# A change to a kernel

A Trainium2 kernel in raw Bass. Each change is traced through the code before it is run; then its result is given, and at the end why.

## The kernel

This version passes the check below. Parts that the changes do not touch are left out, as marked.

~~~python
from contextlib import ExitStack
import numpy as np
import concourse.bass as bass
from concourse import mybir
F32 = mybir.dt.float32
BF16 = mybir.dt.bfloat16
I32 = mybir.dt.int32
U32 = mybir.dt.uint32
F32R = mybir.dt.float32r
ACT = mybir.ActivationFunctionType
ALU = mybir.AluOpType
AX = mybir.AxisListType
B, T, D = 2, 2048, 256
NTOK = B * T
P = 128
KT = D // P
CH = 512
TPC = CH // P
NCH = NTOK // CH
CPS = T // CH
NT = NTOK // P
H0, DH = 16, 16
HG = 4
NS = B * H0 // HG
JT = T // P
VW = 32
SPLIT = 3
Q_PARTS = (0, 0, 1, 1, 0, 2)
K_PARTS = (0, 1, 0, 1, 2, 0)
QROWS = DH * len(Q_PARTS)
EPS = 1e-5
MASKED = -1e30
# ... lines 33 to 37 left out
ST = 512
SPT = ST // P
# ... lines 40 to 46 left out
REGION = NTOK + ST
NSLOT = E1 * REGION + ST
ZW = SPT * D
# ... lines 50 to 53 left out
    def __init__(self, engine, sem, start=0):
        self.engine, self.sem, self.start, self.n = engine, sem, start, 0
    def add(self, instruction):
        instruction.then_inc(self.sem, 1)
        self.n += 1
# ... lines 59 to 63 left out
def first(i):
    return isinstance(i, int) and i == 0
def at(i, step, n):
    return slice(i * step, i * step + n) if isinstance(i, int) else bass.ds(i * step, n)
class Mem:
    of_stage, cleared = [], []
    def __init__(self, nc, stack):
        self.nc, self.stack = nc, stack
    def sb(self, name, shape, dt=F32):
        return self.stack.enter_context(self.nc.sbuf_tensor(name, shape, dt))
    def ps(self, name, shape, dt=F32):
        return self.stack.enter_context(self.nc.psum_tensor(name, shape, dt))
    def sem(self, name):
        taken = self.nc.alloc_semaphore(name)
        Mem.of_stage.append(taken)
        return taken
SA, CA, GA, SB_, CB, GB = range(6)
def modulation(nc, a, k):
    with ExitStack() as stack:
        m = Mem(nc, stack)
        wm = m.sb("wm", [P, 2, KT, 6 * D])
        cT = m.sb("cT", [P, 2, KT, B])
# ... lines 86 to 92 stand in the diff
        product, copied, own = m.sem("mod_product"), m.sem("mod_copied"), m.sem("mod_own")
        x_loaded = [m.sem(f"x_loaded{b}") for b in range(B)]
        LOADS = 6
        with nc.Block() as block:
            @block.gpsimd
            def _(pool):
                for b in range(B):
                    pool.dma_start(k.x[:, b * JT:(b + 1) * JT, :],
                                   a["x"][b * T:(b + 1) * T, :].rearrange("(t p) d -> p t d", p=P)).then_inc(x_loaded[b], 16)
            @block.sync
            def _(sp):
                sp.dma_start(cT[:, 0, :, :], a["cT0"]).then_inc(loaded, 16)
                sp.dma_start(cT[:, 1, :, :], a["cT1"]).then_inc(loaded, 16)
# ... lines 106 to 112 stand in the diff
                act.wait_ge(loaded, 16 * LOADS)
                nc.scalar.activation(silu_c[:, :, :, :], cT[:, :, :, :], ACT.Silu).then_inc(c_ready, 1)
                n = 0
                for layer in range(2):
                    for b in range(B):
                        for half in range(3):
                            act.wait_ge(product, n + 1)
                            nc.scalar.activation(
                                k.mods[layer][:, b, 2 * half:2 * half + 2, :],
                                pm[:, n % 2, :].rearrange("p (s d) -> p s d", s=2), ACT.Copy).then_inc(copied, 1)
# ... lines 123 to 140 left out
            def _(dve):
                nc.vector.memset(ones[:, :], 1.0).then_inc(ones_set, 1)
                dve.wait_ge(ones_set, 1)
# ... lines 144 to 149 left out
                for b in range(B):
                    dve.wait_ge(x_loaded[b], 16)
                    with dve.Fori(b * JT, (b + 1) * JT) as t:
                        nc.vector.bn_stats(out=k.stats[:, at(t, 1, 1), :].rearrange("p o s -> p (o s)"),
                                           in_=k.x[:, at(t, 1, 1), :].rearrange("p o d -> p (o d)"))
# ... lines 155 to 161 stand in the diff
                        own_n.add(nc.vector.tensor_scalar(mods[:, :, which, :], mods[:, :, which, :], 1.0, None, ALU.add))
def guard_gates(nc, k, own, sign, mag):
    for mods in k.mods:
        for which in (GA, GB):
            gate = mods[:, :, which, :]
# ... lines 167 to 205 left out
def projections(nc, a, k):
    with ExitStack() as stack:
# ... lines 208 to 222 left out
        h_ready, turned, hT_high, hT_ready = m.sem("a_h_ready"), m.sem("a_turned"), m.sem("a_hT_high"), m.sem("a_hT_ready")
# ... lines 224 to 228 left out
        own, ones_set = m.sem("a_own"), m.sem("a_ones_set")
# ... lines 230 to 241 left out
        with nc.Block() as block:
# ... lines 243 to 267 left out
                def add(i, qk):
                    pool.wait_ge(qk_taken, 4 * i + 2 * qk + 2)
                    if not first(i):
                        pool.wait_ge(last_part, 2 * i + qk - 1)
                    nc.gpsimd.tensor_tensor(rem[:, qk, :, :], rot[:, qk, 0, :, :], rot[:, qk, 1, :, :],
                                            ALU.add).then_inc(rot_ready, 1)
# ... lines 274 to 330 left out
            def _(act):
# ... lines 332 to 342 left out
                def split(i, qk):
                    act.wait_ge(rot_ready, 2 * i + qk + 1)
                    if not first(i):
                        act.wait_ge(parts_stored[qk], 16 * SPLIT * i)
                    nc.scalar.activation(parts[:, qk, 0, :, :], rem[:, qk, :, :], ACT.Copy).then_inc(rounded, 1)
                    act.wait_ge(rem_ready, 2 * i + qk + 1)
                    nc.scalar.activation(parts[:, qk, 1, :, :], rem[:, qk, :, :], ACT.Copy).then_inc(rounded, 1)
# ... lines 350 to 356 left out
                for cols in columns:
                    nc.scalar.activation(w[:, HI, :, cols], raw[:, :, cols], ACT.Copy).then_inc(w_high, 1)
# ... lines 359 to 361 left out
            def _(pe):
                def turn(i):
# ... lines 364 to 370 left out
                    last.then_inc(turned, 1)
# ... lines 372 to 403 left out
UNITS = sum(TPC * (c + 1) for c in range(CPS))
NBUF = 3
# ... lines 406 to 429 stand in the diff
        o_taken, o_turned, att_ready = m.sem("o_taken"), m.sem("o_turned"), m.sem("att_ready")
# ... lines 431 to 446 stand in the diff
        assert (NS - 2) % NBUF == 0
        def ends_chunk(u):
            c, i, bank, hp = max_units[u]
            return (i, bank, hp) == (TPC - 1, c, HG // 2 - 1)
        def all_stages(engine, stage):
            stage(0, 0, True, 1)
            with engine.Fori(0, (NS - 2) // NBUF) as turn:
# ... lines 454 to 468 stand in the diff
                    src = k.qk_scr[qk, part][at(s, HG * DH, HG * DH), columns].rearrange("(h d) t -> d h t", h=HG)
                    engine.dma_start(dst[DH * g:DH * (g + 1), s % NBUF, :, columns], src).then_inc(loaded, 16)
        def load_values(engine, s, loaded):
            engine.dma_start(va[:, s % NBUF, :, :], k.v_scr[s, :, :, :]).then_inc(loaded, 16)
# ... lines 473 to 492 stand in the diff
                    n = CPS * s + c
                    sp.wait_ge(max_rows_ready, n + 1)
                    sp.dma_start(k.max_scr[c % 2], max_rows[:, c % 2, :]).then_inc(max_stored, 16)
                    sp.wait_ge(max_stored, 16 * n + 16)
                    if not first(n):
                        sp.wait_ge(max_placed, 16 * n)
                    sp.dma_start(qa[QROWS:QROWS + SPLIT, buf, :, c * CH:(c + 1) * CH],
                                 k.max_scr[c % 2].rearrange("(o h) t -> o h t", o=SPLIT)).then_inc(max_placed, 16)
                def stage(s, buf, more, loads):
                    for n in range(UNITS):
                        turned = maxima_turned_at(s, n, more)
# ... lines 504 to 506 left out
                load_stage(sp, 0, slice(T // 2, T), stage0_rest_loaded)
                load_values(sp, 0, stage0_rest_loaded)
                for c in range(2):
                    place(0, 0, c)
# ... lines 511 to 671 stand in the diff
                    step = Count(dve, own, MAX_OWN * n)
                    dve.wait_ge(max_taken, NMAX * s + sum(ends_chunk(u) * (u + 1) for u in range(NMAX) if max_units[u][0] == c))
                    if not first(n):
                        dve.wait_ge(max_turned, n)
                    part = [max_parts[:, :, q, :].rearrange("p i h -> p h i") for q in range(SPLIT)]
                    step.step(nc.vector.tensor_reduce(out=row_max[:, :, :], in_=tile_max[:, :, :, 0:c + 1],
                                                      op=ALU.max, axis=AX.X))
                    step.step(nc.vector.tensor_scalar(part[0], row_max[:, :, :], -1.0, None, ALU.mult))
                    step.step(nc.vector.scalar_tensor_tensor(out=max_rest[:, :, :], in0=row_max[:, :, :], scalar=-1.0,
                                                             in1=part[0], op0=ALU.mult, op1=ALU.subtract))
# ... lines 682 to 692 stand in the diff
                        k.x[:, at(b * JT + c * TPC, 1, TPC), at(s % (H0 // HG), HG * DH, HG * DH)]
                        .rearrange("p u (h d) -> p u h d", h=HG),
                        o[:, :, :, 0:DH], recip[:, :, :].unsqueeze(3).to_broadcast([P, TPC, HG, DH]),
# ... lines 696 to 720 stand in the diff
        w = m.sb("wo", [P, KT, D])
        xin = m.sb("o_xin", [P, 2, TPC, D])
# ... lines 723 to 726 left out
        p_o = m.ps("o_po", [P, TPC, D])
        w_loaded, still_ready = m.sem("o_w_loaded"), m.sem("o_still_ready")
        x_loaded = [m.sem(f"o_x_loaded{n}") for n in range(2)]
        turned, aT_ready, product = m.sem("o_turned_"), m.sem("o_aT_ready"), m.sem("o_product")
        scaled, x1_ready = m.sem("o_scaled"), m.sem("o_x1_ready")
        with nc.Block() as block:
            @block.sync
            def _(sp):
                def load(i, par):
                    sp.dma_start(xin[:, par, :, :],
                                 a["x"][at(i, CH, CH), :].rearrange("(u p) d -> p u d", p=P)).then_inc(x_loaded[par], 16)
# ... lines 738 to 745 left out
            def _(act):
                def chunk(i):
                    if not first(i):
                        act.wait_ge(turned, i)
                    nc.scalar.activation(still[:, :, :], k.x[:, at(i, TPC, TPC), :], ACT.Copy).then_inc(still_ready, 1)
                    act.wait_ge(turned, i + 1)
                    if not first(i):
                        act.wait_ge(product, i)
                    nc.scalar.activation(aT[:, :, :], p_t[:, :, :], ACT.Copy).then_inc(aT_ready, 1)
# ... lines 755 to 758 left out
            def _(pe):
                def chunk(i):
# ... lines 761 to 765 left out
                    last.then_inc(turned, 1)
# ... lines 767 to 792 left out
def top1_experts(nc, a, k):
# ... lines 794 to 796 left out
    with ExitStack() as stack:
# ... lines 798 to 811 left out
        loaded = m.sem("c_loaded")
        w_high, w_ready = m.sem("c_w_high"), m.sem("c_w_ready")
        h_centered, h_scaled, h_ready = m.sem("c_h_centered"), m.sem("c_h_scaled"), m.sem("c_h_ready")
        turned, hT_high, hT_ready, gate_psum = m.sem("c_turned"), m.sem("c_hT_high"), m.sem("c_hT_ready"), m.sem("c_gate_psum")
        picked, onehot_ready, expert_psum = m.sem("c_picked"), m.sem("c_onehot_ready"), m.sem("c_expert_psum")
# ... lines 817 to 822 stand in the diff
            tile(1, 1, 2)
            with engine.Fori(1, NT // 2 - 1) as i:
# ... lines 825 to 830 left out
        with nc.Block() as block:
            @block.sync
            def _(sp):
                sp.dma_start(raw_gate[:, :, :], a["gateT"].rearrange("(k p) n -> p k n", p=P)).then_inc(loaded, 16)
# ... lines 835 to 840 stand in the diff
                    pool.wait_ge(h_centered, t + 1)
# ... lines 842 to 870 left out
            def _(act):
                def round_hT(t, par):
                    act.wait_ge(turned, t + 1)
                    nc.scalar.activation(hT[:, par, HI, :, :], p_t[:, :, :], ACT.Copy).then_inc(hT_high, 1)
                def tile(t, par, more):
# ... lines 876 to 880 left out
                    for e in range(HALF, E0):
                        act.wait_ge(expert_psum, BANKS * t + e // EPB + 1)
                        nc.scalar.activation(terms[:, e - HALF, :], p_e[:, e // EPB, (e % EPB) * D:(e % EPB + 1) * D],
                                             ACT.Copy, scale=onehot[:, par, e:e + 1]).then_inc(taken_act, 1)
                act.wait_ge(loaded, 16 * LOADS)
                nc.scalar.activation(gate[:, HI, :, :], raw_gate[:, :, :], ACT.Copy).then_inc(w_high, 1)
                for bank in range(BANKS):
                    nc.scalar.activation(bank_of(w, HI, bank), raw[:, :, bank * CH:(bank + 1) * CH], ACT.Copy).then_inc(w_high, 1)
# ... lines 889 to 891 left out
            def _(pe):
                def turn(t, par):
# ... lines 894 to 898 left out
                    last.then_inc(turned, 1)
# ... lines 900 to 910 left out
                def experts(t, par, bank):
                    if first(t):
                        pe.wait_ge(w_ready, bank + 2)
                    elif bank < BANKS // 2:
                        pe.wait_ge(taken_dve, HALF * (t - 1) + EPB * (bank + 1))
                    else:
                        pe.wait_ge(taken_act, HALF * (t - 1) + EPB * (bank - BANKS // 2 + 1))
# ... lines 918 to 930 left out
            def _(dve):
# ... lines 932 to 960 left out
                def tile(t, par, more):
# ... lines 962 to 971 left out
                    if more:
                        rest_of_hT(t + 1, 1 - par)
                    if not first(t):
# ... lines 975 to 980 stand in the diff
                center(1, 1)
# ... lines 982 to 985 left out
def layer1(nc, a, k):
    with ExitStack() as stack:
# ... lines 988 to 994 left out
        iota, later, ones = m.sb("r_iota", [P, E1]), m.sb("r_later", [P, P]), m.sb("r_ones", [P, P])
# ... lines 996 to 1021 left out
        count, nhalf, both = m.sb("r_count", [P, E1]), m.sb("r_nhalf", [P, E1]), m.sb("r_both", [P, 2, E1])
        ends, start = m.sb("r_ends", [P, 2, 2, E1]), m.sb("r_start", [P, 2, E1])
        base, tail_f = m.sb("r_base", [P, 2, E1]), m.sb("r_tail_f", [P, E1])
# ... lines 1025 to 1028 left out
        zeros = u_sb[:, 0, 0, :]
# ... lines 1030 to 1032 left out
        p_o = m.ps("d_po", [P, TPC, D])
# ... lines 1034 to 1043 left out
        turned, copied = m.sem("l_turned"), m.sem("l_copied")
# ... lines 1045 to 1067 left out
        with nc.Block() as block:
# ... lines 1069 to 1092 left out
            def _(pool):
# ... lines 1094 to 1096 left out
                def bias_rows(j):
# ... lines 1098 to 1100 left out
                    rows = h[:, j // B % 2, j % B, :, :]
# ... lines 1102 to 1247 left out
            def _(pe):
# ... lines 1249 to 1280 left out
                def scores(j):
                    if j == 0:
                        pe.wait_ge(small_loaded, 16 * SMALL_LOADS)
                    pe.wait_ge(copied, turn_no[2, j] + 1)
                    if j >= B:
                        pe.wait_ge(ranked, j // B)
                    for u in range(TPC):
                        for kt in range(KT):
                            last = nc.tensor.matmul(p_l[:, j % 2, u, :], zT[:, j % 2, kt, u * P:(u + 1) * P],
                                                    w_l[:, kt, :], start=kt == 0, stop=kt == KT - 1)
                    last.then_inc(logit_psum, 1)
# ... lines 1292 to 1333 left out
            def _(dve):
# ... lines 1335 to 1370 left out
                def weigh(j):
# ... lines 1372 to 1374 left out
                    rows = xn_all[:, rows_of(j), :]
# ... lines 1376 to 1400 left out
                def residual(c, n):
                    j = B * c + n
                    hh, x = h[:, c % 2, n, :, :], k.x[:, rows_of(j), :]
# ... lines 1404 to 1413 left out
                def spread(j):
                    rows = rows_of(j)
# ... lines 1416 to 1576 left out
def routed_experts(nc, a, k):
    with ExitStack() as stack:
# ... lines 1579 to 1595 left out
        turned, xT_high, xT_ready = m.sem("f_turned"), m.sem("f_xT_high"), m.sem("f_xT_ready")
# ... lines 1597 to 1606 left out
        def piece(q, one, two):
            which, n = pieces[q]
# ... lines 1609 to 1617 left out
        with nc.Block() as block:
            @block.sync
            def _(sp):
                def load(t):
                    size, par = SIZES[t], t % 2
                    if t:
                        sp.wait_ge(turned, t)
                    row = sp.value_load(k.rows[0:1, t:t + 1], min_val=0, max_val=NSLOT - ST)
                    sp.dma_start(x[:, 0:size // P, :], k.x_slots[bass.ds(row, size), :].rearrange("(u p) d -> p u d", p=P)
                                 ).then_inc(x_loaded, 16)
                    if t >= 2:
                        sp.wait_ge(w1_ready, PIECES1 * (t - 1))
                        sp.wait_ge(w2_ready, PIECES2 * (t - 1))
                    e = sp.value_load(k.owners[0:1, t:t + 1], min_val=0, max_val=E1 - 1)
                    for ab, src in enumerate((a["W1a"], a["W1b"])):
                        sp.dma_start(raw1[:, par, ab * KT:(ab + 1) * KT, :],
                                     src[bass.ds(e, 1), :, :].rearrange("o (k p) f -> p (o k) f", p=P)
                                     ).then_inc(w1_loaded[par], 16)
                    sp.dma_start(raw2[:, par, :, :], a["W2"][bass.ds(e, 1), :, :].rearrange("o (k p) d -> p (o k) d", p=P)
                                 ).then_inc(w2_loaded[par], 16)
                    if t >= 2:
                        sp.wait_ge(y_ready, t - 1)
                    sp.dma_start(b1[:, par, :], a["b1"][bass.ds(e, 1), :, :].rearrange("o p f -> (o p) f")
                                 ).then_inc(b_loaded[par], 16)
                    sp.dma_start(b2[:, par, :], a["b2"][bass.ds(e, 1), :].rearrange("o d -> (o d)").partition_broadcast(P)
                                 ).then_inc(b_loaded[par], 16)
# ... lines 1644 to 1851 left out
                    sp.wait_ge(stored[par], 16 * (NCH // 2))
class Kept:
# ... lines 1854 to 1860 stand in the diff
        self.spread, self.neghalf = m.sb("spread", [P, NT]), m.sb("neghalf", [P, NT])
# ... lines 1862 to 1867 left out
        self.owners, self.rows = m.sb("owners", [P, NTILES], I32), m.sb("rows", [P, NTILES], I32)
# ... lines 1869 to 1873 left out
        self.x_slots, self.y_slots = dram("x_slots", [NSLOT, D]), dram("y_slots", [NSLOT, D])
# ... lines 1875 to 1882 left out
    for sem in Mem.of_stage:
        nc.sync.sem_clear(sem)
    for sem in Mem.cleared:
# ... lines 1886 to 1910 left out
def lay_out(inputs):
# ... lines 1912 to 1940 left out
    table = np.concatenate([lin, np.multiply(lin, HT), experts * REGION, experts, experts])
    a["tile_table"] = np.tile(table.astype(np.float32), (P, 1))
    theta = np.power(np.float32(10000.0), np.float32(-2.0) * np.arange(DH // 2, dtype=np.float32) / np.float32(DH))
    angle = (np.arange(T, dtype=np.float32)[:, None] * theta[None, :]).T.repeat(2, axis=0)
# ... lines 1945 to 1952 stand in the diff
    from concourse.bass_utils import run_bass_kernel_spmd
# ... lines 1954 to 1961 left out
~~~

## The check

Each version is built for the chip and then run in the instruction-level simulator with its race detector on. The run must end, and the outputs must be finite and agree with the reference within bounds. A version can fail by a data race, a semaphore race, a deadlock, NaN or inf, wrong values, a read of memory that it has not written, or a refusal by the build. The simulator fills memory that was never written with NaN and refuses most reads of bytes that still belong to an earlier tile. The race detector takes semaphore waits and drains, with what follows from them, as order. Queue order serves between TensorE's matmuls and transposes, except in the row-tile case below; on another engine it does not order a compute instruction's write after an earlier compute instruction's read, whatever the distance. It also counts as data races, when nothing orders them, two engines on one PSUM bank and 32-partition quadrant, reads included; two matmuls from different row tiles of one tiling mode into one bank and quadrant; and two Pool instructions in which different Q7 cores both read or both write the same 16 partitions, the cores being counted from each operand's start partition. A wait on an engine's compute instruction covers its earlier compute instructions. Most reads of SBUF or PSUM bytes last written under another tensor's name are refused, padding included.

## Change 1, to the kernel above

~~~diff
--- before.py
+++ after.py
@@ -86,7 +86,7 @@
         silu_c = m.sb("silu_c", [P, 2, KT, B])
         ones = m.sb("mod_ones", [P, P])
         cb = m.sb("cb", [P, 2, KT, B, P])
-        masks = m.sb("masks_f32", [P, 2, P])
+        masks = m.sb("masks_f32", [P, P])
         pm = m.ps("pmod", [P, 2, 2 * D])
         loaded = k.constants_loaded
         c_ready, cb_ready, ones_set = m.sem("silu_c_ready"), m.sem("cb_ready"), m.sem("mod_ones_set")
@@ -106,7 +106,7 @@
                 for layer, name in enumerate(("wmod0", "wmod1")):
                     sp.dma_start(wm[:, layer, :, :], a[name].rearrange("(k p) n -> p k n", p=P)).then_inc(loaded, 16)
                 sp.dma_start(k.ident[:, :], a["ident"]).then_inc(loaded, 16)
-                sp.dma_start(masks[:, :, :], a["masks"]).then_inc(loaded, 16)
+                sp.dma_start(masks[:, :], a["masks"]).then_inc(loaded, 16)
                 sp.wait_ge(loaded, 16 * LOADS)
             @block.scalar
             def _(act):
@@ -155,7 +155,7 @@
                 dve.wait_ge(loaded, 16 * LOADS)
                 own_n = Count(dve, own)
                 own_n.add(nc.vector.tensor_copy(k.identb[:, :], k.ident[:, :]))
-                own_n.add(nc.vector.tensor_copy(k.masks[:, :, :], masks[:, :, :]))
+                own_n.add(nc.vector.tensor_copy(k.masks[:, :], masks[:, :]))
                 dve.wait_ge(copied, 6 * B)
                 for mods in k.mods:
                     for which in (CA, CB):
@@ -406,24 +406,25 @@
 def attention(nc, a, k):
     with ExitStack() as stack:
         m = Mem(nc, stack)
+        NPROBS, NSCORES = 3, 3
         qa = m.sb("qa", [P, NBUF, HG, T], BF16)
         ka = m.sb("ka", [P, NBUF, HG, T], BF16)
         va = m.sb("va3", [P, NBUF, JT, HG * VW])
-        probs = m.sb("probs", [P, 2, HG, CH])
+        probs = m.sb("probs", [P, NPROBS, HG, CH])
         tile_max = m.sb("tile_max", [P, HG, TPC, CPS])
         row_max = m.sb("row_max", [P, HG, TPC])
         max_rest = m.sb("max_rest", [P, HG, TPC])
         max_parts = m.sb("max_parts", [P, TPC, SPLIT, HG], BF16)
         max_rows = m.sb("max_rows", [SPLIT * HG, 2, CH], BF16)
-        o_sb = m.sb("o_sb", [P, 2, CH])
+        o_sb = m.sb("o_sb", [P, CH])
         recip = m.sb("recip", [P, TPC, HG])
-        p_s = m.ps("p_s", [P, 2, CH])
+        p_s = m.ps("p_s", [P, NSCORES, CH])
         p_m = m.ps("p_m", [P, 2, 2, CH])
         p_o = m.ps("p_o", [P, CH])
-        p_misc = m.ps("p_misc", [P, CH])
         stage_loaded, stage0_loaded = [m.sem(f"stage_loaded{n}") for n in range(NBUF)], m.sem("stage0_loaded")
         stage0_rest_loaded = m.sem("stage0_rest_loaded")
         scores_ready, probs_ready, probs_used = m.sem("scores_ready"), m.sem("probs_ready"), m.sem("probs_used")
+        diag_masked = m.sem("diag_masked")
         max_scores, max_taken = m.sem("max_scores"), m.sem("max_taken")
         max_parts_ready, max_turned, max_rows_ready = m.sem("max_parts_ready"), m.sem("max_turned"), m.sem("max_rows_ready")
         max_stored, max_placed = m.sem("max_stored"), m.sem("max_placed")
@@ -431,16 +432,24 @@
         ones_set, own, recip_ready = m.sem("ones_set"), m.sem("b_own"), m.sem("recip_ready")
         sign, mag = (probs[:, 0, n, :].rearrange("p (b d) -> p b d", b=B) for n in range(2))
         gates_own = m.sem("b_gates_own")
-        zeros, zeros_set, slots_zeroed = m.sb("zeros", [P, ZW]), m.sem("zeros_set"), m.sem("slots_zeroed")
         LOADS = 2 * len(Q_PARTS) + 1
         NMAX = 2 * UNITS
         MAX_OWN = 4
-        ZEROS = -(-(NSLOT // ST) // (NS - 1))
         units = [(c, j) for c in range(CPS) for j in range(TPC * (c + 1))]
         max_units = [(c, i, bank, hp) for c in range(CPS) for i in range(TPC) for bank in range(c + 1)
                      for hp in range(HG // 2)]
         assert len(max_units) == NMAX == 2 * len(units)
+        diag_no = {}
+        for n, (c, j) in enumerate(units):
+            if j >= TPC * c:
+                diag_no[n] = len(diag_no)
+        DIAGS = len(diag_no)
         MAX_LEAD = 22
+        MAXIMA = [(2, 1), (1, 0), (1, 0), (1, 0), (2, 1), (1, 2), (2, 1), (1, 0), (2, 0), (2, 0),
+                  (2, 0), (1, 1), (1, 0), (2, 0), (2, 1), (1, 0), (2, 1), (1, 1), (1, 1), (2, 0),
+                  (2, 1), (1, 0), (1, 0), (1, 1), (2, 1), (1, 1), (1, 1), (1, 0), (1, 0), (2, 1),
+                  (1, 0), (2, 1), (1, 2), (2, 1), (1, 0), (2, 1), (1, 1), (1, 1), (1, 1), (1, 0)]
+        assert sum(map(sum, MAXIMA)) == NMAX
         TURN_MAXIMA = {5: (2, False), 19: (3, False), 23: (0, True), 31: (1, True)}
         AFTER_O, AFTER_TURN_O = 0, 3
         assert UNITS - MAX_LEAD == 18 and AFTER_TURN_O == TPC - 1
@@ -454,15 +463,66 @@
                 for n in range(1, NBUF + 1):
                     stage(NBUF * turn + n, n % NBUF, True, turn + (n + 1) // NBUF + ((n + 1) % NBUF > 0))
             stage(NS - 1, (NS - 1) % NBUF, False, 0)
-        def max_unit(s, n, more):
-            if n + MAX_LEAD < UNITS:
-                return s, n + MAX_LEAD
-            return (s + 1, n + MAX_LEAD - UNITS) if more else None
+        def maxima_of(n, pair, more):
+            u0 = 2 * MAX_LEAD + sum(map(sum, MAXIMA[:n])) + (MAXIMA[n][0] if pair else 0)
+            return [u for u in range(u0, u0 + MAXIMA[n][pair]) if u < NMAX or more]
         def maxima_turned_at(s, n, more):
             c, following = TURN_MAXIMA.get(n, (None, False))
             if c is None or following and not more:
                 return None
             return (s + 1 if following else s), c
+        def output_at(s, n):
+            c, j = units[n]
+            if j != AFTER_TURN_O or not c and first(s):
+                return None
+            return (s, c - 1) if c else (s - 1, CPS - 1)
+        M_ORDER, S_ORDER = [], []
+        for n, (c, j) in enumerate(units):
+            M_ORDER += [("max", u) for pair in range(2) for u in maxima_of(n, pair, True)]
+            S_ORDER += [("exp", HG * n + h) for h in range(HG)]
+            if n in TURN_MAXIMA:
+                S_ORDER.append(("rows", CPS * TURN_MAXIMA[n][1] + TURN_MAXIMA[n][0]))
+            if j == AFTER_TURN_O:
+                M_ORDER.append(("out", c - 1))
+        M_AT, S_AT = {x: i for i, x in enumerate(M_ORDER)}, {x: i for i, x in enumerate(S_ORDER)}
+        assert len(M_ORDER) % 2 == 0
+        def m_bank(x):
+            return M_AT[x] % 2
+        def s_bank(x, buf):
+            return (M_SHIFT * buf + S_AT[x]) % NSCORES
+        M_SHIFT = len(S_ORDER) % NSCORES
+        def wait_m_bank(pe, s, x, more):
+            i = M_AT[x] - 2
+            if i < 0:
+                what, which = M_ORDER[i]
+                which -= NMAX if what == "max" else CPS
+                if first(s):
+                    what, which = "max", 2 * MAX_LEAD + i
+            else:
+                what, which = M_ORDER[i]
+            if first(s) and (what, which) == ("out", -1):
+                what, which = M_ORDER[i - 2]
+            if not more and what == "max" and which >= NMAX:
+                while what == "max" and which >= NMAX:
+                    i -= 2
+                    what, which = M_ORDER[i]
+            if what == "max":
+                pe.wait_ge(max_taken, NMAX * s + which + 1)
+            else:
+                pe.wait_ge(att_ready, CPS * s + which + 2)
+        def wait_s_bank(pe, s, x, more):
+            i = S_AT[x] - NSCORES
+            if i < 0 and first(s):
+                if i + NSCORES < 2:
+                    pe.wait_ge(max_rows_ready, i + NSCORES + 1)
+                return
+            if not more and S_ORDER[i][0] == "rows" and S_ORDER[i][1] >= CPS:
+                i -= NSCORES
+            what, which = S_ORDER[i]
+            if what == "rows":
+                pe.wait_ge(max_rows_ready, CPS * (s if i >= 0 else s - 1) + which + 1)
+            else:
+                pe.wait_ge(probs_ready, HG * UNITS * s + which + 1 - (0 if i >= 0 else HG * UNITS))
         def load_stage(engine, s, columns, loaded):
             for g, (qp, kp) in enumerate(zip(Q_PARTS, K_PARTS)):
                 for dst, qk, part in ((qa, 0, qp), (ka, 1, kp)):
@@ -473,20 +533,29 @@
         with nc.Block() as block:
             @block.gpsimd
             def _(pool):
-                nc.gpsimd.memset(ka[QROWS:QROWS + SPLIT, :, :, :], 1.0).then_inc(ones_set, 1)
-                for s in range(1, NS):
-                    if s == 1:
-                        pool.wait_ge(stage0_rest_loaded, 16 * LOADS)
+                def load(s):
                     if s >= NBUF:
                         pool.wait_ge(probs_used, UNITS * (s - NBUF + 1))
                     load_stage(pool, s, slice(0, T), stage_loaded[s % NBUF])
                     load_values(pool, s, stage_loaded[s % NBUF])
-                    if s == 1:
-                        pool.wait_ge(zeros_set, 1)
-                    for t in range((s - 1) * ZEROS, min(s * ZEROS, NSLOT // ST)):
-                        pool.dma_start(k.y_slots[t * ST:(t + 1) * ST, :].rearrange("(p u) d -> p (u d)", p=P), zeros[:, :]
-                                       ).then_inc(slots_zeroed, 16)
-                pool.wait_ge(slots_zeroed, 16 * (NSLOT // ST))
+                def mask(s, n):
+                    c, j = units[n]
+                    lo = (j - TPC * c) * P
+                    for h in range(HG):
+                        pool.wait_ge(probs_ready, HG * (UNITS * s + n) + h + 1)
+                        block_ = probs[:, (UNITS * s + n) % NPROBS, h, lo:lo + P]
+                        last = nc.gpsimd.affine_select(block_, block_, pattern=[[1, P]], compare_op=ALU.is_ge, fill=0.0, base=0,
+                                                       channel_multiplier=-1)
+                    last.then_inc(diag_masked, 1)
+                nc.gpsimd.memset(ka[QROWS:QROWS + SPLIT, :, :, :], 1.0).then_inc(ones_set, 1)
+                pool.wait_ge(stage0_rest_loaded, 16 * LOADS)
+                for s in range(1, NBUF):
+                    load(s)
+                for s in range(NS):
+                    for n in diag_no:
+                        mask(s, n)
+                    if s + NBUF < NS:
+                        load(s + NBUF)
             @block.sync
             def _(sp):
                 def place(s, buf, c):
@@ -511,161 +580,142 @@
                 all_stages(sp, stage)
             @block.tensor
             def _(pe):
-                def maximum(s, buf, u):
+                def maximum(s, buf, u, at_bank):
                     c, i, bank, hp = max_units[u]
                     width = CH if bank < c else P * (i + 1)
-                    if u >= 2 or not first(s):
-                        pe.wait_ge(max_taken, NMAX * s + u - 1)
                     for hh in range(2):
                         hd = 2 * hp + hh
                         q0 = (c * TPC + i) * P
-                        last = nc.tensor.matmul(p_m[:, u % 2, hh, 0:width], qa[0:QROWS, buf, hd, q0:q0 + P],
+                        last = nc.tensor.matmul(p_m[:, at_bank, hh, 0:width], qa[0:QROWS, buf, hd, q0:q0 + P],
                                                 ka[0:QROWS, buf, hd, bank * CH:bank * CH + width],
                                                 start=True, stop=bank < c)
                         if bank == c:
-                            last = nc.tensor.matmul(p_m[:, u % 2, hh, width - P:width], k.identb[:, :],
-                                                    k.masks[:, 0, :], start=False, stop=True)
+                            last = nc.tensor.matmul(p_m[:, at_bank, hh, width - P:width], k.identb[:, :],
+                                                    k.masks[:, :], start=False, stop=True)
                     last.then_inc(max_scores, 1)
-                def scores(s, buf, n, h):
+                def scores(s, buf, n, h, more):
                     c, j = units[n]
                     lo = max(0, j - TPC * c) * P
-                    if HG * n + h >= 2 or not first(s):
-                        pe.wait_ge(probs_ready, HG * (UNITS * s + n) + h - 1)
-                    last = nc.tensor.matmul(p_s[:, h % 2, lo:CH], ka[0:QROWS + SPLIT, buf, h, j * P:(j + 1) * P],
-                                            qa[0:QROWS + SPLIT, buf, h, c * CH + lo:(c + 1) * CH],
-                                            start=True, stop=j < TPC * c)
-                    if j >= TPC * c:
-                        last = nc.tensor.matmul(p_s[:, h % 2, lo:lo + P], k.identb[:, :], k.masks[:, 1, :],
-                                                start=False, stop=True)
-                    last.then_inc(scores_ready, 1)
+                    x = ("exp", HG * n + h)
+                    wait_s_bank(pe, s, x, more)
+                    nc.tensor.matmul(p_s[:, s_bank(x, buf), lo:CH], ka[0:QROWS + SPLIT, buf, h, j * P:(j + 1) * P],
+                                     qa[0:QROWS + SPLIT, buf, h, c * CH + lo:(c + 1) * CH],
+                                     start=True, stop=True).then_inc(scores_ready, 1)
                 def values(s, buf, n):
                     c, j = units[n]
                     lo = max(0, j - TPC * c) * P
-                    pe.wait_ge(probs_ready, HG * (UNITS * s + n) + HG)
+                    if n in diag_no:
+                        pe.wait_ge(diag_masked, DIAGS * s + diag_no[n] + 1)
+                    else:
+                        pe.wait_ge(probs_ready, HG * (UNITS * s + n) + HG)
                     if j == 0 and (c or not first(s)):
                         pe.wait_ge(o_taken, CPS * s + c)
                     for h in range(HG):
                         last = nc.tensor.matmul(p_o[VW * h:VW * (h + 1), lo:CH], va[:, buf, j, VW * h:VW * (h + 1)],
-                                                probs[:, n % 2, h, lo:CH], start=j == 0, stop=j == TPC * (c + 1) - 1)
+                                                probs[:, (buf * UNITS + n) % NPROBS, h, lo:CH], start=j == 0, stop=j == TPC * (c + 1) - 1)
                     last.then_inc(probs_used, 1)
-                def turn_maxima(n):
+                def turn_maxima(n, at_bank):
                     pe.wait_ge(max_parts_ready, n + 1)
-                    rows = p_misc[:, :].bitcast(BF16)
+                    rows = p_s[:, at_bank, :].bitcast(BF16)
                     for i in range(TPC):
                         last = nc.tensor.transpose(rows[0:SPLIT * HG, i * P:(i + 1) * P],
                                                    max_parts[:, i, :, :].rearrange("p s h -> p (s h)"), k.identb[:, :])
                     last.then_inc(max_turned, 1)
-                def turn_outputs(n, parity):
-                    pe.wait_ge(o_taken, n + 1)
+                def turn_outputs(s, c, at_bank):
+                    pe.wait_ge(o_taken, CPS * s + c + 1)
                     for u in range(TPC):
-                        last = nc.tensor.transpose(p_misc[:, u * P:(u + 1) * P], o_sb[:, parity, u * P:(u + 1) * P],
+                        last = nc.tensor.transpose(p_m[:, at_bank, 0, u * P:(u + 1) * P], o_sb[:, u * P:(u + 1) * P],
                                                    k.ident[:, :])
                     last.then_inc(o_turned, 1)
-                def turn_m(s, c):
-                    if c == 2 and not first(s):
-                        pe.wait_ge(att_ready, CPS * s + 1)
-                    elif c == 0:
-                        pe.wait_ge(max_rows_ready, CPS * s)
-                    elif c == 2:
-                        pe.wait_ge(max_rows_ready, 2)
-                    elif c == 3:
-                        pe.wait_ge(att_ready, CPS * s + 3)
-                    else:
-                        pe.wait_ge(att_ready, CPS * s)
-                    turn_maxima(CPS * s + c)
-                def turn_o(s, c, more):
-                    if c == 1:
-                        pe.wait_ge(att_ready, CPS * s + 2)
-                    elif c == 0:
-                        pe.wait_ge(max_rows_ready, CPS * s + 3)
-                    elif c == 2:
-                        pe.wait_ge(max_rows_ready, CPS * s + (5 if more else 4))
-                    else:
-                        pe.wait_ge(max_rows_ready, CPS * s + (6 if more else 4))
-                        if not more:
-                            pe.wait_ge(att_ready, CPS * s + 4)
-                    turn_outputs(CPS * s + c, c % 2)
                 def stage(s, buf, more, loads):
                     nbuf = (buf + 1) % NBUF
                     for n, (c, j) in enumerate(units):
                         if j == 0:
                             pe.wait_ge(max_placed, 16 * (CPS * s + c + 1))
-                        for h in range(HG):
-                            scores(s, buf, n, h)
-                            if h == 1:
+                        for pair in range(2):
+                            scores(s, buf, n, 2 * pair, more)
+                            scores(s, buf, n, 2 * pair + 1, more)
+                            if pair:
                                 if n:
                                     values(s, buf, n - 1)
                                 elif not first(s):
                                     values(s - 1, (buf - 1) % NBUF, UNITS - 1)
-                        w = max_unit(s, n, more)
-                        if w:
-                            own_stage = n + MAX_LEAD < UNITS
-                            if w[1] == 0:
-                                pe.wait_ge(stage_loaded[nbuf], 16 * LOADS * loads)
-                            for u in (2 * w[1], 2 * w[1] + 1):
-                                maximum(w[0], buf if own_stage else nbuf, u)
+                            for u in maxima_of(n, pair, more):
+                                if u == NMAX:
+                                    pe.wait_ge(stage_loaded[nbuf], 16 * LOADS * loads)
+                                wait_m_bank(pe, s, ("max", u), more)
+                                if u < NMAX:
+                                    maximum(s, buf, u, m_bank(("max", u)))
+                                else:
+                                    maximum(s + 1, nbuf, u - NMAX, m_bank(("max", u)))
                         turned = maxima_turned_at(s, n, more)
                         if turned:
-                            turn_m(*turned)
-                        if j == AFTER_TURN_O and c:
-                            turn_o(s, c - 1, more)
-                        elif j == AFTER_TURN_O and not first(s):
-                            turn_o(s - 1, CPS - 1, True)
+                            x = ("rows", CPS * TURN_MAXIMA[n][1] + TURN_MAXIMA[n][0])
+                            wait_s_bank(pe, s, x, more)
+                            turn_maxima(CPS * turned[0] + turned[1], s_bank(x, buf))
+                        out = output_at(s, n)
+                        if out:
+                            x = ("out", c - 1)
+                            wait_m_bank(pe, s, x, more)
+                            turn_outputs(*out, m_bank(x))
                 pe.wait_ge(stage0_loaded, 16 * (LOADS - 1))
                 for u in range(2 * MAX_LEAD):
                     if max_units[u][:3] == (CPS // 2, 0, 0) and u % 2 == 0:
                         pe.wait_ge(stage0_rest_loaded, 16 * LOADS)
-                    maximum(0, 0, u)
+                    if u >= 2:
+                        pe.wait_ge(max_taken, u - 1)
+                    maximum(0, 0, u, u % 2)
                     if ends_chunk(u):
-                        c = max_units[u][0]
-                        if c:
-                            pe.wait_ge(max_rows_ready, c)
-                        turn_maxima(c)
+                        turn_maxima(max_units[u][0], max_units[u][0])
                 pe.wait_ge(ones_set, 1)
                 all_stages(pe, stage)
                 values(NS - 1, (NS - 1) % NBUF, UNITS - 1)
-                turn_o(NS - 1, CPS - 1, False)
+                pe.wait_ge(att_ready, CPS * NS - 1)
+                pe.wait_ge(max_taken, NMAX * NS)
+                turn_outputs(NS - 1, CPS - 1, 0)
             @block.scalar
             def _(act):
-                def exponentials(s, n):
+                def exponentials(s, buf, n):
                     c, j = units[n]
                     lo = max(0, j - TPC * c) * P
-                    if n >= 2 or not first(s):
-                        act.wait_ge(probs_used, UNITS * s + n - 1)
+                    if n >= NPROBS or not first(s):
+                        act.wait_ge(probs_used, UNITS * s + n - NPROBS + 1)
                     for h in range(HG):
                         act.wait_ge(scores_ready, HG * (UNITS * s + n) + h + 1)
-                        nc.scalar.activation(probs[:, n % 2, h, lo:CH], p_s[:, h % 2, lo:CH], ACT.Exp,
+                        nc.scalar.activation(probs[:, (buf * UNITS + n) % NPROBS, h, lo:CH],
+                                             p_s[:, s_bank(("exp", HG * n + h), buf), lo:CH], ACT.Exp,
                                              scale=DH ** -0.5).then_inc(probs_ready, 1)
                 def take_o(s, c, n_last):
                     act.wait_ge(probs_used, UNITS * s + n_last + 1)
-                    nc.scalar.activation(o_sb[:, c % 2, :], p_o[:, :], ACT.Copy).then_inc(o_taken, 1)
-                def take_rows(n, c):
+                    nc.scalar.activation(o_sb[:, :], p_o[:, :], ACT.Copy).then_inc(o_taken, 1)
+                def take_rows(n, c, at_bank):
                     act.wait_ge(max_turned, n + 1)
                     if not (isinstance(n, int) and n < 2):
                         act.wait_ge(max_stored, 16 * (n - 1))
-                    nc.scalar.activation(max_rows[:, c % 2, :], p_misc[:, :].bitcast(BF16)[0:SPLIT * HG, 0:CH],
+                    nc.scalar.activation(max_rows[:, c % 2, :], p_s[:, at_bank, :].bitcast(BF16)[0:SPLIT * HG, 0:CH],
                                          ACT.Copy).then_inc(max_rows_ready, 1)
                 def stage(s, buf, more, loads):
                     for n, (c, j) in enumerate(units):
-                        exponentials(s, n)
+                        exponentials(s, buf, n)
                         if j == AFTER_O and c:
                             take_o(s, c - 1, n - 1)
                         elif j == AFTER_O and not first(s):
                             take_o(s - 1, CPS - 1, UNITS - 1)
-                        turned = maxima_turned_at(s, n - 1, more)
+                        turned = maxima_turned_at(s, n, more)
                         if turned:
-                            take_rows(CPS * turned[0] + turned[1], turned[1])
+                            at_bank = s_bank(("rows", CPS * TURN_MAXIMA[n][1] + TURN_MAXIMA[n][0]), buf)
+                            take_rows(CPS * turned[0] + turned[1], turned[1], at_bank)
                 for c in range(2):
-                    take_rows(c, c)
+                    take_rows(c, c, c)
                 all_stages(act, stage)
                 take_o(NS - 1, CPS - 1, UNITS - 1)
             @block.vector
             def _(dve):
-                def take_max(s, u):
+                def take_max(s, u, at_bank):
                     c, i, bank, hp = max_units[u]
                     width = CH if bank < c else P * (i + 1)
                     dve.wait_ge(max_scores, NMAX * s + u + 1)
-                    nc.vector.tensor_reduce(out=tile_max[:, 2 * hp:2 * hp + 2, i, bank], in_=p_m[:, u % 2, :, 0:width],
+                    nc.vector.tensor_reduce(out=tile_max[:, 2 * hp:2 * hp + 2, i, bank], in_=p_m[:, at_bank, :, 0:width],
                                             op=ALU.max, axis=AX.X).then_inc(max_taken, 1)
                 def split_max(s, c):
                     n = CPS * s + c
@@ -682,11 +732,11 @@
                     step.step(nc.vector.tensor_copy(part[1], max_rest[:, :, :]))
                     nc.vector.tensor_tensor(part[2], max_rest[:, :, :], part[1], ALU.subtract).then_inc(max_parts_ready, 1)
                     assert step.n == MAX_OWN
-                def divide(s, c):
+                def divide(s, c, at_bank):
                     n = CPS * s + c
                     b = s // (H0 // HG)
                     dve.wait_ge(o_turned, n + 1)
-                    o = p_misc[:, :].rearrange("p (u h w) -> p u h w", u=TPC, h=HG)
+                    o = p_m[:, at_bank, 0, :].rearrange("p (u h w) -> p u h w", u=TPC, h=HG)
                     nc.vector.reciprocal(recip[:, :, :], o[:, :, :, DH]).then_inc(recip_ready, 1)
                     dve.wait_ge(recip_ready, n + 1)
                     nc.vector.tensor_tensor(
@@ -696,25 +746,23 @@
                         ALU.mult).then_inc(att_ready, 1)
                 def stage(s, buf, more, loads):
                     for n, (c, j) in enumerate(units):
-                        w = max_unit(s, n, more)
-                        if w:
-                            for u in (2 * w[1], 2 * w[1] + 1):
-                                take_max(w[0], u)
-                                if ends_chunk(u):
-                                    split_max(w[0], max_units[u][0])
-                        if j == AFTER_TURN_O and c:
-                            divide(s, c - 1)
-                        elif j == AFTER_TURN_O and not first(s):
-                            divide(s - 1, CPS - 1)
-                nc.vector.memset(zeros[:, :], 0.0).then_inc(zeros_set, 1)
+                        for pair in range(2):
+                            for u in maxima_of(n, pair, more):
+                                of, v = (s, u) if u < NMAX else (s + 1, u - NMAX)
+                                take_max(of, v, m_bank(("max", u)))
+                                if ends_chunk(v):
+                                    split_max(of, max_units[v][0])
+                        out = output_at(s, n)
+                        if out:
+                            divide(*out, m_bank(("out", c - 1)))
                 nc.vector.memset(recip[:, :, :], 0.0).then_inc(att_ready, 1)
                 guard_gates(nc, k, Count(dve, gates_own), sign, mag)
                 for u in range(2 * MAX_LEAD):
-                    take_max(0, u)
+                    take_max(0, u, u % 2)
                     if ends_chunk(u):
                         split_max(0, max_units[u][0])
                 all_stages(dve, stage)
-                divide(NS - 1, CPS - 1)
+                divide(NS - 1, CPS - 1, 0)
 def output_projection(nc, a, k):
     with ExitStack() as stack:
         m = Mem(nc, stack)
@@ -817,6 +865,7 @@
         taken_dve, taken_act = m.sem("c_taken_dve"), m.sem("c_taken_act")
         paired, half_ready, summed = m.sem("c_paired"), m.sem("c_half_ready"), m.sem("c_summed")
         own = m.sem("c_own")
+        zeros, zeros_set, slots_zeroed = m.sb("zeros", [P, ZW]), m.sem("zeros_set"), m.sem("slots_zeroed")
         LOADS, PICKS = 3, 3
         def all_tiles(engine, tile):
             tile(0, 0, 2)
@@ -835,6 +884,11 @@
                 sp.dma_start(iota[:, :], a["iota8"]).then_inc(loaded, 16)
                 sp.dma_start(raw[:, :, :], a["expertT"].rearrange("(k p) n -> p k n", p=P)).then_inc(loaded, 16)
                 sp.wait_ge(loaded, 16 * LOADS)
+                sp.wait_ge(zeros_set, 1)
+                with sp.Fori(0, NSLOT // ST) as t:
+                    sp.dma_start(k.y_slots[at(t, ST, ST), :].rearrange("(p u) d -> p (u d)", p=P), zeros[:, :]
+                                 ).then_inc(slots_zeroed, 16)
+                sp.wait_ge(slots_zeroed, 16 * (NSLOT // ST))
             @block.gpsimd
             def _(pool):
                 def scale(t, par):
@@ -975,6 +1029,7 @@
                         finish(t - 1, 1 - par)
                     if more:
                         pick(t + 1, 1 - par)
+                nc.vector.memset(zeros[:, :], 0.0).then_inc(zeros_set, 1)
                 aggregate(nc, Count(dve, own), k).then_inc(k.ve_ready, 1)
                 dve.wait_ge(k.rstd_ready, 2)
                 center(0, 0)
@@ -1854,7 +1909,7 @@
     def __init__(self, nc, m):
         self.ident = m.sb("ident", [P, P])
         self.identb = m.sb("identb", [P, P], BF16)
-        self.masks = m.sb("masks", [P, 2, P], BF16)
+        self.masks = m.sb("masks", [P, P], BF16)
         self.mods = [None, m.sb("mods1", [P, B, 6, D])]
         self.stats = m.sb("stats", [P, NT, 6])
         self.mean, self.ve, self.rstd = m.sb("mean", [P, NT]), m.sb("ve", [P, NT]), m.sb("rstd", [P, NT])
@@ -1945,8 +2000,7 @@
     sign = np.where(np.arange(DH) % 2 == 0, -1, 1).astype(np.float32)[:, None]
     a["trig"] = np.stack([np.tile(np.cos(angle), (P // DH, 1)), np.tile(sign * np.sin(angle), (P // DH, 1))], axis=1)
     a["ident"] = np.eye(P, dtype=np.float32)
-    later = np.triu(np.full((P, P), MASKED, np.float32), 1)
-    a["masks"] = np.stack([later, later.T], axis=1)
+    a["masks"] = np.triu(np.full((P, P), MASKED, np.float32), 1)
     return {n: np.ascontiguousarray(v) for n, v in a.items()}
 def kernel(**inputs):
     import concourse.bacc as bacc
~~~

### Trace

1. The diff, in order.
- masks: `masks_f32`, `k.masks` and `a["masks"]` go from [P,2,P] to [P,P].
- attention tensors: `probs` 2→3 slots, `p_s` 2→3 banks, `o_sb` 2→1, `p_misc` removed, `diag_masked` added, `zeros` moved out.
- tables: `MAXIMA`, `M_ORDER`, `S_ORDER`, with `m_bank`, `s_bank`, `wait_m_bank`, `wait_s_bank`.
- Pool: `mask` by `affine_select`, loads regrouped.
- TensorE: bank arguments, new waits, a new closing `turn_outputs(NS - 1, CPS - 1, 0)`.
- ScalarE: three-slot `probs`, `take_rows` at unit n.
- VectorE: `take_max` and `divide` take a bank.
- `top1_experts`: `zeros` memset, SP loop into `k.y_slots`.

2. Constants. UNITS = 4+8+12+16 = 40, NS = 8, NMAX = 80, LEAD covers u = 0..43. The four rows of `MAXIMA` sum to 20+20+19+21 = 80, so the assert holds. Diagonal units are 0-3, 8-11, 20-23, 36-39, giving DIAGS = 16.

3. Space. PSUM is 3 (`p_s`) + 4 (`p_m`) + 1 (`p_o`) = 8 banks, the full 16 KiB per partition. SBUF in attention: `qa` 49152, `ka` 49152, `va` 24576, `probs` 24576, `max_rows` 2048, `o_sb` 2048, small ones 544: 152096 bytes. Growth over the old version is 8192 − 2048 − 4096 = 2048, less 256 for `k.masks`. With `k.x` 32768, two `mods` 24576 and the printed small kept tensors 2432, the sum is 211872 against about 208 KiB. Some kept tensors are left out, so the total cannot be closed; the printed part fits.

4. Does the diagonal mask race with its neighbours? `mask` waits `probs_ready` per head, then selects in place where column − row ≥ 0, which keeps query ≥ key. `values` waits `diag_masked, DIAGS * s + diag_no[n] + 1`. The slot is rewritten after `probs_used, UNITS * s + n - NPROBS + 1`, three units later. The slot from `buf * UNITS + n` equals that from `UNITS * s + n` modulo 3, as buf = s mod 3. GpSimd touches only SBUF here. Ordered.

5. Could Pool block itself? `load(3)` comes after stage 0's masks and waits `probs_used` 40; `values(0, .., 39)` is issued in unit 0 of stage 1, before `values` of stage 1 unit 0 asks for its mask. The old wait on `stage0_rest_loaded` is kept before `load(1)`. No cycle.

6. The `p_s` ring. `S_ORDER` holds 160 + 4 = 164 entries, shift 2, so stage s starts at 2s mod 3 and `M_SHIFT * buf` agrees. In stage 0 entries 0 and 1 wait `max_rows_ready` 1 and 2, matching prologue banks 0 and 1; entry 2 finds an unused bank. Later i < 0 maps to exponentials 157..159 of the stage before. Removed `rows` entries in the last stage step back by three. It holds.

7. The `p_m` ring, positions by hand: unit 0 gives u 44..46 at 0..2, unit 3 gives u 49 at 5 and out −1 at 6, unit 7 puts out 0 at 17, unit 15 puts out 1 at 33. Through unit 27, 20+20+15 = 55 maxima precede, and three outs, so out 2 is at 58: bank 0. Total is 84, even, so banks repeat per stage. Positions 0 and 1 wait for u 42 and 43. Position 8 in stage 0 skips the absent out −1 to position 4, u 48.

8. The last stage. Maxima with u ≥ 80 vanish. Out 2 at 58 steps back to position 38, u 79, so it waits `max_taken` 560 + 80. That is right.

9. Turn order. u 47, 79, 87, 103 finish in units 1, 17, 21, 30; the turns stand at 5, 19, 23, 31. Each `split_max` needs only the turn before it, so no cycle appears here. `o_sb` with one slot: the next `take_o` waits on `probs_used` of matmuls issued after the transposes that read it; a wait on an engine's compute instruction covers its earlier compute instructions.

10. What value of `att_ready` marks a finished `divide`? `memset(recip...)` adds 1 and each `divide` adds 1 on its final instruction, so output k is read out of PSUM at k + 2. `wait_m_bank` uses `CPS * s + which + 2`, in agreement.

11. The closing block reads `pe.wait_ge(att_ready, CPS * NS - 1)`, which is 31, so it covers output 29, which is stage 7's out 1. Then `turn_outputs(NS - 1, CPS - 1, 0)` writes `p_m[:, 0, 0, ...]`. The last reader of bank 0 is output 30, stage 7's out 2, by step 7, and that completes at 32. The removed `turn_o` with `more` false waited `CPS * s + 4` = 32. The new number is one short.

12. Does another wait cover output 30's `divide`? `max_taken, NMAX * NS` = 640 is met by u 79 in unit 17 of stage 7, before that divide in VectorE's queue. `o_taken` 32 comes from ScalarE, whose waits in units 28..39 are `scores_ready` and `probs_used`, from TensorE. TensorE's own waits there are `probs_ready` and `diag_masked`; the `rows` turn of unit 31 is dropped. `max_placed` for c = 3 was waited at unit 24. None descends from `divide` of output 30. The reciprocal and the multiply both read bank 0 there, unordered with the transposes. The Trainium skill's PSUM page says two engines on one bank and quadrant collide, TensorE write against VectorE read included.

13. The rest, briefly. `zeros` in `top1_experts` is set by VectorE, `zeros_set` is awaited by SP, and the loop's total `16 * (NSLOT // ST)` is awaited whole. `k.masks[:, :]` is cast from the loaded fp32 masks before use.

14. Forecast: no earlier refusal or deadlock follows from the printed lines; the unseen SBUF total is the main rival. The unordered pair in step 12 is in the semaphores themselves, whatever the timing, so a data race on `p_m` bank 0 at attention's end is expected.

Verdict before the run: it fails with a data race (chance of passing: 6 in 100).

### Result

The version failed with a data race.

~~~text
PsumBankConflict: PSUM bank conflict (core 0): PE WRITE(p_m) and the earlier DVE READ(p_m) both use PSUM bank 3, partitions 0-31, and nothing orders them: the earlier instruction is DVE instruction #1038 and engine PE is only synchronized with DVE instructions through #1036.
Prior Instruction I-14715 : DVE TensorTensor wait:S[recip_ready]>=31 out=[dt.float32@x_set+6336:[[8192, 128], [256, 4], [1, 64]]] in=[dt.float32@p_m_set:[[2048, 128], [32, 16], [1, 16]], dt.float32@recip_set:[[16, 128], [1, 16], [0, 16]]] op=AluOpType.mult  update:S[att_ready]++1
Current Instruction I-9345 :  PE Matmult wait:S[o_taken]>=32 out=[dt.float32@p_m_set:[[2048, 128], [1, 128]]] in=[dt.float32@ident_set:[[128, 128], [1, 128]], dt.float32@o_sb_set:[[512, 128], [1, 128]]] start_tensor_calc=True stop_tensor_calc=True is_transpose=True tile_size=(128, 128) tile_position=(0, 0) 
~~~

## Trying a fix

Steps 11 and 12 found this fault. The `DVE TensorTensor` with `S[recip_ready]>=31` is output 30's multiply, whose increment makes `att_ready` 32; the PE transpose after `o_taken` 32 follows only a wait for 31, hence synchronization through DVE #1036, not #1038.

~~~diff
--- before.py
+++ after.py
@@ -671,5 +671,5 @@
                 all_stages(pe, stage)
                 values(NS - 1, (NS - 1) % NBUF, UNITS - 1)
-                pe.wait_ge(att_ready, CPS * NS - 1)
+                pe.wait_ge(att_ready, CPS * NS)
                 pe.wait_ge(max_taken, NMAX * NS)
                 turn_outputs(NS - 1, CPS - 1, 0)
~~~

At 32, `att_ready` counts the memset and outputs 0 to 30, so both reads of bank 0 by output 30 precede the closing transposes. Output 31's divide, which would give 33, is not awaited, and output 30 needs nothing from the closing block, so no deadlock arises. The other `att_ready` waits already use output number plus 2. The remaining risk is a fault in later stages that the stop concealed, such as the moved zeroing of `k.y_slots`, or wrong values. Chance of passing: 88 in 100.

The patched version passed the check.

The run confirms that waiting for 32 removes the reported conflict; the patched version was not run on a chip. The patch cures the fault, giving up only overlap with output 30's divide. In the cause, "follows only a wait for 31" omits `max_taken` 640, and "hence" is false: #1036 is the last `split_max` subtraction, awaited through `max_parts_ready`. The wait for 32 also orders output 30's multiply, which reads `recip`, before output 31's reciprocal, which overwrites it and waits only for `o_turned` 32. Slot 1 in both closing calls, with the wait kept at 31, would part the PSUM accesses but leave that pair on `recip` unordered (not run).

## Why change 1 failed

The deciding rule is the check's: two engines on one PSUM bank and quadrant need an order, reads included. A wait for at least a count supplies one for the instructions whose increments that count cannot do without and, in this check, where such an instruction is a compute instruction, for the earlier compute instructions of the same engine.

Before the change the closing transposes wrote `p_misc`, and `turn_o` awaited the divide that had last read it. The Trainium skill's PSUM page makes such an overlap a collision with wrong data. On a chip the divide stands 12 units earlier, so an actual overlap is not shown (not run).

The trace in hindsight. The forecast was right, and by the true cause. Step 11 decided it, and step 12 ruled out the other orders.

Recounted and agreeing: positions 58 and 38 in `M_ORDER`, the 84 and 164 ring entries, and u 79 in unit 17.

Step 3 rested on left-out lines for the kept tensors, and its sum of the printed ones is incomplete: it omits `owners` and `rows`, whose width `NTILES` is not printed. The patched version differs in this wait alone and passes, so the doubts about space, the Pool order and the `p_s` ring are settled for the simulator. No second fault showed.

To carry over. When an output moves into a rotating PSUM bank, work out for each hand-written wait after the loop which reader last used that bank, and compare the semaphore value that reader produces, initial increments included, with the value awaited. Do the same for any single buffer, such as `recip`, that the next use overwrites.
